# A change to a kernel

A Trainium2 kernel in Tile. Each change is traced through the code before it is run; then its result is given, and at the end why.

## The inputs

From the reference program:

~~~python
kernel_name = 'mk_xattn_ffn_d2_seqx_r8_22d154'
~~~

The reference program's inputs, by name, type and shape:

~~~text
x: float32 [32, 56, 256]
ctx_2048: float32 [32, 1500, 256]
mask_BxS2_bk0: bool [32, 1500]
L0_xattn_decay: float32 []
L0_xattn_W_in: float32 [256, 256]
L0_xattn_b_in: float32 [256]
L0_xattn_W_out: float32 [256, 256]
L0_xattn_b_out: float32 [256]
L0_xattn_gamma: float32 [256]
L0_xattn_beta: float32 [256]
L0_ffn_gate_w: float32 [16, 256]
L0_ffn_w_gate: float32 [16, 176, 256]
L0_ffn_w_up: float32 [16, 176, 256]
L0_ffn_w_down: float32 [16, 256, 176]
L1_ffn_gate_w: float32 [2, 256]
L1_ffn_w_gate: float32 [2, 1024, 256]
L1_ffn_w_up: float32 [2, 1024, 256]
L1_ffn_w_down: float32 [2, 256, 1024]
~~~

## The kernel

This version passes the check below. Parts that the changes do not touch are left out, as marked.

~~~python
from contextlib import ExitStack
import concourse.bass as bass
import concourse.tile as tile
from concourse import mybir
from concourse.masks import make_identity
# ... lines 6 to 11 stand in the diff
AX = mybir.AxisListType
ET = mybir.EngineType
PSUM = bass.MemoryType.PSUM
DRAM = bass.MemoryType.DRAM
P = 128
B, S, D, T = 32, 56, 256, 1500
KD = D // P
NP = B // 2
TOK = 2 * S
NM, JM = 3, 4
NCH = NM * JM
TS = (T - P * JM) // (NM - 1)
TD = P * JM - TS
Q = 32
NE = D // Q
CW = NCH * D
NRING, NXTRA = 5, 4
E0, F0, K0 = 16, 176, 6
E1, F1 = 2, 1024
NQ1 = 4
NU1 = E1 * NQ1
# ... lines 33 to 39 stand in the diff
NB0 = (B * S * K0 + E0 * (P - 1)) // P
NY1 = 3
NB1 = B * S // P + 1
WP = 2 * D + 2
EPS = 1e-5
BIG = 1e30
GONE = -3e38
JW = 3
WIN = P * JW
LATE = T - WIN
SPAN = 2048
FAR = 1 << 17
ISC = 1.0 / 16.0
@with_exitstack
def xattn_ffn_kernel(
    ctx: ExitStack,
    tc: tile.TileContext,
    x: bass.AP,
    cx: bass.AP,
# ... lines 59 to 62 left out
    w_out: bass.AP,
    b_out: bass.AP,
    gamma: bass.AP,
    beta: bass.AP,
    gw0: bass.AP,
    wg0: bass.AP,
    wu0: bass.AP,
    wd0: bass.AP,
    gw1: bass.AP,
    wg1: bass.AP,
    wu1: bass.AP,
    wd1: bass.AP,
    out: bass.AP,
):
    nc = tc.nc
    V, A, PE, G = nc.vector, nc.scalar, nc.tensor, nc.gpsimd
    const = ctx.enter_context(tc.tile_pool(name="const", bufs=1))
    small = ctx.enter_context(tc.tile_pool(name="small", bufs=4))
    at2 = ctx.enter_context(tc.tile_pool(name="at2", bufs=2))
# ... lines 82 to 87 stand in the diff
    cxf = cx.rearrange("b t d -> (b t) d")
    ident = const.tile([P, P], F32, name="ident")
    make_identity(nc, ident)
    ones = const.tile([P, P], F32, name="ones")
    G.memset(ones, 1.0)
    before = const.tile([P, P], F32, name="before")
    G.memset(before, 1.0)
    G.affine_select(
        out=before, in_=before, compare_op=ALU.is_gt, fill=0.0,
        base=0, pattern=[[1, P]], channel_multiplier=-1,
    )
    eps = const.tile([P, 1], F32, name="eps")
    G.memset(eps, EPS)
    valid = const.tile([P, 1], F32, name="valid")
    V.tensor_reduce(
        valid, ident.rearrange("p (h s) -> p h s", s=64)[:, :, 0:S], AX.XY, ALU.add
    )
    row = const.tile([P, 1], F32, name="row")
    V.tensor_reduce(row, before, AX.X, ALU.add)
# ... lines 107 to 112 left out
    V.tensor_scalar(far, valid, -float(FAR), float(FAR - 1), ALU.mult, ALU.add)
    e16 = const.tile([P, E0], F32, name="e16")
    V.tensor_tensor_scan(e16, ones[:, 0:E0], ones[:, 0:E0], -1.0, ALU.mult, ALU.add)
    ids = const.tile([P, NP], F32, name="ids")
    V.tensor_scalar(ids, e16, float(P), row, ALU.mult, ALU.add)
    i128 = const.tile([1, NB1], F32, name="i128")
# ... lines 119 to 121 left out
    V.tensor_scalar(i128, i128, float(P), None, ALU.mult)
    xr = const.tile([P, NP, D], F32, name="xr")
    G.memset(xr, 0.0)
    gw0_sb = const.tile([P, KD, E0], F32, name="gw0_sb")
    gw1_sb = const.tile([P, KD, E1], F32, name="gw1_sb")
    sel = const.tile([P, NP, E0], F32, name="sel")
    pos = const.tile([P, NP, E0], F32, name="pos")
    lvl = const.tile([P, NP, E0], F32, name="lvl")
    idx = const.tile([P, NB0], I32, name="idx")
    ei = const.tile([1, P], I32, name="ei")
# ... lines 132 to 137 stand in the diff
    slots = [ring[:, i, :].rearrange("p (j d) -> p j d", d=D) for i in range(NRING)]
    def load_ctx(b, c):
        nc.sync.dma_start(
            out=c.rearrange("p (m j) d -> p m (j d)", j=JM),
            in_=bass.AP(cx.tensor, b * T * D, [[JM * D, P], [TS * D, NM], [1, JM * D]]),
        )
    def start_of(b):
        return nc.sync.value_load(starts[0:1, b : b + 1], min_val=0, max_val=LATE)
    def window(p, h):
        j = (2 * p + h) % 4 * JW
        return slots[p // 2 if p < 8 else p // 2 + 1][:, j : j + JW, :]
    def load_window(b):
        nc.sync.dma_start(
            out=window(b // 2, b % 2).rearrange("p j d -> p (j d)"),
            in_=cxf[bass.ds(start_of(b) + b * T, WIN), :].rearrange("(p j) d -> p (j d)", j=JW),
        )
    def stats(src):
        st = small.tile([P, 6], F32, tag="st", name="st")
        mv = small.tile([P, 4], F32, tag="mv", name="mv")
        V.bn_stats(out=st, in_=src)
        V.bn_aggr(out=mv[:, 0:2], in_=st)
        return mv
    def inverse_root(dst, var):
        A.activation(dst, var, AF.Ln, bias=eps)
        A.activation(dst, dst, AF.Exp, scale=-0.5)
    def turned_rows(pool, ps, tag, xn):
        tp = ps.tile([P, 512], F32, tag=tag, name="tp")
# ... lines 165 to 182 left out
    def w0_down_pieces():
        half = E0 // 2
        for e in range(half):
            for c in range(2):
                r = 0
                while r < H0:
# ... lines 189 to 192 left out
                    yield lambda r=r, n=n, e=e, o=o, f=f, k=k: nc.sync.dma_start(
# ... lines 194 to 197 left out
    with tc.tile_pool(name="p1", bufs=1) as p1, tc.tile_pool(name="p3", bufs=3) as p3, tc.tile_pool(
        name="xn", bufs=4
    ) as xnp, tc.tile_pool(name="z", bufs=4) as zp, tc.tile_pool(name="p1_ps", bufs=5, space=PSUM) as ps, tc.tile_pool(
        name="p1_acc", bufs=2, space=PSUM
    ) as psa, tc.tile_pool(name="p1_own", bufs=1, space=PSUM) as pso, ExitStack() as p1x:
# ... lines 203 to 249 left out
        cr = ps.tile([P, 512], F32, tag="ps", name="cr")
# ... lines 251 to 258 left out
        cf = ps.tile([P, 512], F32, tag="ps", name="cf")
# ... lines 260 to 291 left out
            wp = ps.tile([P, 512], F32, tag="ps", name="wp")
# ... lines 293 to 299 left out
            wp = ps.tile([P, 512], F32, tag="ps", name="wp")
# ... lines 301 to 308 left out
        cp = ps.tile([P, 512], F32, tag="ps", name="cp")
# ... lines 310 to 313 left out
        vp = ps.tile([P, 512], F32, tag="ps", name="vp")
        for e in range(KD):
            PE.matmul(
                vp[:, 0:D], lhsT=bcol[:, e : e + 1].to_broadcast([P, P]), rhs=wout_sb[:, e, :],
# ... lines 318 to 321 left out
        A.copy(cvec, vp[0:1, 0:D])
# ... lines 323 to 326 left out
        V.tensor_copy(t3[:, 1:2], lower)
        V.memset(t3[:, 2:3], 1.0)
        takes = p1.tile([3, P], F32, name="takes")
        tk = ps.tile([P, 512], F32, tag="ps", name="tk")
        PE.transpose(tk[0:3, 0:P], t3, ident)
# ... lines 332 to 337 stand in the diff
        iota = p1.tile([P, P], F32, name="iota")
        V.tensor_tensor_scan(iota, ones, ones, 0.0, ALU.mult, ALU.add)
        i99 = p2.tile([P, 2, NB0], F32, name="i99")
        V.tensor_scalar(i99[:, 0, :], iota[:, 0:NB0], -float(NOT), None, ALU.add)
        om = p2.tile([P, 4], F32, name="om")
        V.tensor_reduce(
            om[:, 1:2], ident.rearrange("p (g o l) -> p g o l", o=2, l=NLP)[:, :, 1, :], AX.XY,
            ALU.add,
        )
        V.tensor_scalar(om[:, 0:1], om[:, 1:2], -1.0, 1.0, ALU.mult, ALU.add)
        for o in range(2):
            V.tensor_scalar(om[:, 2 + o : 3 + o], om[:, o : o + 1], 0.5, -0.5, ALU.mult, ALU.add)
        for o in (1, 0):
# ... lines 351 to 357 stand in the diff
        V.tensor_scalar(row1, row, 1.0, None, ALU.add)
        base0 = p1.tile([P, E0], F32, name="base0")
        V.memset(base0, 0.0)
        zc = {}
        st = p1.tile([P, NP, 6], F32, name="sts")
        mva = p1.tile([P, NP, 2], F32, name="mva")
        rsa = p1.tile([P, NP], F32, name="rsa")
        def first_stats(o):
            for p in range(o, o + 4):
                V.bn_stats(out=st[:, p, :], in_=xr[:, p, :])
                V.bn_aggr(out=mva[:, p, :], in_=st[:, p, :])
            inverse_root(rsa[:, o : o + 4], mva[:, o : o + 4, 1])
        def first_rows(o):
            for p in range(o, o + 2):
                zc[p] = zp.tile([P, D], F32, tag="z", name="z")
                G.tensor_scalar(
                    zc[p], xr[:, p, :], mva[:, p, 0:1], rsa[:, p : p + 1],
                    ALU.subtract, ALU.mult,
# ... lines 376 to 381 left out
        def sum_in_columns(p):
            sp = ps.tile([P, 512], F32, tag="ps", name="sp")
# ... lines 384 to 394 left out
            sT = ps.tile([P, 512], F32, tag="ps", name="sT")
# ... lines 396 to 402 left out
            bp = ps.tile([P, 512], F32, tag="ps", name="bp")
            PE.matmul(bp[:, 0:D], lhsT=takes, rhs=sm, start=True, stop=True)
            keep(p, bp=bp)
        def first_norm(p):
            V.tensor_tensor(zc[p], zc[p], pend[p]["bp"][:, 0:D], ALU.add)
            mv = stats(zc[p])
            inverse_root(mv[:, 2:3], mv[:, 1:2])
            keep(p, mv=mv)
        def residual(p):
            mv = pend[p]["mv"]
# ... lines 413 to 417 left out
        def second_root(p):
            mv = pend[p]["mv"]
            inverse_root(mv[:, 2:3], mv[:, 1:2])
        def second_norm(p):
            mv = pend[p]["mv"]
            xn = xnp.tile([P, D], F32, tag="xn", name="xn")
# ... lines 424 to 431 left out
        def gate(p):
            lp = ps.tile([P, 512], F32, tag="ps", name="lp")
# ... lines 434 to 454 left out
            rk = ps.tile([P, 512], F32, tag="ps", name="rk")
# ... lines 456 to 462 left out
        def places(p):
# ... lines 464 to 468 left out
            off = small.tile([P, E0], F32, tag="off", name="off")
            V.scalar_tensor_tensor(
                off, lvl[:, p, :], -float(P), pos[:, p, :], ALU.mult, ALU.add
            )
            V.scalar_tensor_tensor(off, off, 1.0, sel[:, p, :], ALU.add, ALU.mult)
            v = vals[:, p % 2]
            V.tensor_tensor(
                v[:, :, 0, :], e16.unsqueeze(1).to_broadcast([P, E0, NLP]),
                lvl[:, p, :].unsqueeze(2).to_broadcast([P, E0, NLP]), ALU.is_equal,
            )
            V.reciprocal(nm[:, 1:2], nm[:, 1:2])
            V.scalar_tensor_tensor(
                v[:, :, 1, :], v[:, :, 0, :], nm[:, 1:2],
                pr.unsqueeze(2).to_broadcast([P, E0, NLP]), ALU.mult, ALU.mult,
            )
            A.activation(v[:, :, 0, :], v[:, :, 0, :], AF.Copy, scale=ids[:, p : p + 1])
# ... lines 485 to 491 stand in the diff
                off[:, 0:n].unsqueeze(2).to_broadcast([P, n, P]), ALU.is_equal,
            )
            for i in range(n, NE):
                G.tensor_scalar(oh[:, i, :], iota, off[:, i : i + 1], None, ALU.is_equal)
            pend[p].setdefault("hots", []).append(oh)
        def busy(n):
            for _ in range(n):
                d = psa.tile([P, 512], F32, tag="acc", name="d")
                PE.matmul(
                    d, lhsT=ident, rhs=slots[B % NRING][:, 0:2, :].rearrange("p j d -> p (j d)"),
                    start=True, stop=True,
                )
        def sorted_in(p, h=None):
            t = pend[p]
            for e in range(E0) if h is None else range(NE * h, NE * h + NE):
                c, g = divmod(e, 4)
                PE.matmul(
                    owned[Q * g : Q * g + Q, c, :],
                    lhsT=vals[:, p % 2, e].rearrange("p o l -> p (o l)"),
# ... lines 511 to 528 left out
        V.tensor_tensor_reduce(
            out=seen, in0=at_t, in1=mrow, scale=1.0, scalar=0.0, op0=ALU.mult, op1=ALU.max,
            accum_out=ends[:, 0:1],
        )
        V.tensor_scalar(at_t, at_t, -1.0, float(SPAN + 1), ALU.mult, ALU.add)
        V.tensor_tensor_reduce(
            out=seen, in0=at_t, in1=mrow, scale=1.0, scalar=0.0, op0=ALU.mult, op1=ALU.max,
            accum_out=ends[:, 1:2],
# ... lines 537 to 630 left out
        bp = ps.tile([P, 512], F32, tag="ps", name="bp")
# ... lines 632 to 653 left out
        bl = ps.tile([P, 512], F32, tag="ps", name="bl")
# ... lines 655 to 660 left out
        ex = p2.tile([P, 1], F32, name="ex")
# ... lines 662 to 668 left out
        ep = ps.tile([P, 512], F32, tag="ps", name="ep")
# ... lines 670 to 674 left out
    def expert_blocks(nb, nq, f, w, ei, wk, ptr, pgu, pht, py, rows_of, done, ahead, wgt=None, side=None):
# ... lines 676 to 680 left out
        xT, at, hs, hT, y = {}, {}, {}, {}, {}
# ... lines 682 to 701 left out
        def turn(i, u):
            tp = pht.tile([P, 512], F32, tag="ht", name="tp")
            a = hs.pop((i, u))
            for c in range(2):
                PE.transpose(tp[0:h, c * P : (c + 1) * P], a[:, c * h : (c + 1) * h], ident)
            hT[i, u] = wk.tile([h, 2 * P], F32, tag="hT", name="hT")
            V.tensor_copy(hT[i, u], tp[0:h, 0 : 2 * P])
        def down(i, u):
# ... lines 710 to 718 left out
            if u == nq - 1:
                done(i, y.pop(i))
        xb = {i: rows_of(i) for i in range(min(ahead, nb))}
        xT[0] = turned_rows(wk, ptr, "tr", xb.pop(0))
        if side:
            side(-1)
        for t in range(len(units) + 2):
            if t < len(units):
                gate_up(*units[t])
            if 0 <= t - 1 < len(units):
                turn(*units[t - 1])
            if t < len(units) and units[t][1] == nq // 2 and units[t][0] + 1 < nb:
                i = units[t][0] + 1
                if i + ahead - 1 < nb:
                    xb[i + ahead - 1] = rows_of(i + ahead - 1)
                xT[i] = turned_rows(wk, ptr, "tr", xb.pop(i))
            if t >= 2:
                down(*units[t - 2])
            if side:
# ... lines 738 to 769 stand in the diff
        yield lambda: V.tensor_scalar(i, v.bitcast(I32), 1, None, ALU.logical_shift_right)
        yield lambda: V.tensor_scalar(i, i, -1.0, float(0x5F3759DF), ALU.mult, ALU.add)
        c = small.tile([P, 1], F32, tag="nw", name="c")
        for _ in range(3):
# ... lines 774 to 823 stand in the diff
    with tc.manual_schedule(
# ... lines 825 to 831 stand in the diff
    ) as pht, tc.tile_pool(name="f0_y", bufs=2, space=PSUM) as py:
        zrow = rt.tile([P, WP], F32, name="zrow")
        G.memset(zrow, 0.0)
        G.memset(zrow[:, WP - 1 : WP], float(FAR))
        def rows_of(i):
            xb = xbp.tile([P, D], F32, tag="xb", name="xb")
            G.indirect_dma_start(
                out=xb, out_offset=None, in_=xn0,
                in_offset=bass.IndirectOffsetOnAxis(ap=idx[:, i : i + 1], axis=0),
            )
            return xb
        def done(i, y):
            yb = wk.tile([P, D], F32, tag="yb", name="yb")
            A.copy(yb, y[:, 0:D])
            nc.sync.dma_start(out=ys0[i * P : (i + 1) * P, :], in_=yb)
        ra = rt.tile([P, NP, E0], F32, name="ra")
        rt1 = rt.tile([P, NP, E0], F32, name="rt1")
        t8s = rt.tile([P, NP, 8], F32, name="t8s")
        def ways(a, b):
            n = b - a
            q = slice(a, b)
            def over(t):
                return t.unsqueeze(1).to_broadcast([P, n, E0])
            for l in range(levels_of(b - 1)):
                yield lambda l=l: V.scalar_tensor_tensor(
                    rt1[:, q] if l else ra[:, q], lvl[:, q], float(l), over(slot[:, l, :]),
                    ALU.is_equal, ALU.mult,
                )
                if l:
                    yield lambda: V.tensor_tensor(ra[:, q], ra[:, q], rt1[:, q], ALU.add)
            yield lambda: V.tensor_tensor(ra[:, q], ra[:, q], lvl[:, q], ALU.subtract)
            yield lambda: V.scalar_tensor_tensor(
                ra[:, q], ra[:, q], float(P), pos[:, q], ALU.mult, ALU.add
            )
            yield lambda: V.scalar_tensor_tensor(
                ra[:, q], ra[:, q], 1.0 - P, sel[:, q], ALU.add, ALU.mult
            )
# ... lines 869 to 880 stand in the diff
            for k in range(KD):
                PE.matmul(
                    gdp[:, k * P : (k + 1) * P], lhsT=gcol[:, k : k + 1].to_broadcast([P, P]),
                    rhs=ident, start=True, stop=True,
                )
# ... lines 886 to 894 stand in the diff
                        next_ = ways_.pop(0)
# ... lines 896 to 941 stand in the diff
    def load_w1():
        for m, w in ((0, wg1), (1, wu1)):
            for k in range(KD):
                nc.sync.dma_start(
                    out=w1_sb[:, :, (2 * k + m) * fq : (2 * k + m + 1) * fq],
                    in_=w[:, k, :].rearrange("p (e f) -> p e f", f=fq),
                )
        nc.sync.dma_start(
            out=w1_sb[:, :, 2 * KD * fq : W1].rearrange("p e (c d) -> p e c d", d=D),
            in_=wd1.rearrange("p (e c) d -> p e c d", c=2),
        )
    so = ctx.enter_context(tc.tile_pool(name="so", bufs=1))
# ... lines 954 to 1019 stand in the diff
            op = po.tile([P, 512], F32, tag="op", name="op")
            for j in range(JW):
                for h in range(2):
                    PE.matmul(
                        op[64 * h : 64 * h + 64, 0:D],
                        lhsT=pT[:, j, 64 * h : 64 * h + 64], rhs=window(p, h)[:, j, :],
                        start=(j == 0), stop=(j == JW - 1),
                    )
            return op
        GP = 4
        dd = so.tile([P, NP], F32, name="dd")
        cum = so.tile([P, GP + 1, E1], F32, name="cum")
        G.memset(cum, 0.0)
        pay = {}
        def sort_rows(p, op, nb):
            pay[p] = payp.tile([P, WP], F32, tag="pay", name="pay")
# ... lines 1036 to 1045 stand in the diff
                gx, pay[p][:, 0:D], 1.0, gd, ALU.mult, ALU.mult, accum_out=dd[:, p : p + 1]
            )
        def sort_four(o):
            d = dd[:, o : o + GP]
            s = small.tile([P, GP, E1], F32, tag="s1", name="s1")
            V.tensor_scalar(s[:, :, 0], d, 0.0, valid, ALU.is_ge, ALU.mult)
            V.tensor_scalar(s[:, :, 1], s[:, :, 0], valid, None, ALU.subtract)
            w = small.tile([P, GP], F32, tag="w1", name="w1")
            V.scalar_tensor_tensor(w, d, -1.0, d, ALU.mult, ALU.min)
            A.activation(w, w, AF.Exp)
            V.tensor_scalar(w, w, 1.0, None, ALU.add)
            V.reciprocal(w, w)
            for i in range(GP):
                V.tensor_tensor(cum[:, i + 1, :], cum[:, i, :], s[:, i, :], ALU.add)
                A.copy(pay[o + i][:, 2 * D : 2 * D + 1], w[:, i : i + 1])
            return s
        def sort_rank(s, ps, tag):
            rk = ps.tile([P, 512], F32, tag=tag, name="rk")
# ... lines 1064 to 1095 left out
        def order_of_blocks():
            n0 = ppt.tile([P, 512], F32, tag="pt", name="n0")
# ... lines 1098 to 1100 left out
            V.scalar_tensor_tensor(
                blk1[:, 0:NY1], blk1[:, 0:NY1], fr[:, 0:1], ones[:, 0:NY1], ALU.is_le, ALU.mult,
                accum_out=fr[:, 1:2],
# ... lines 1104 to 1113 left out
            V.tensor_scalar(idx1, blk1, float(P), row, ALU.mult, ALU.add)
            V.tensor_scalar(
                e1i[:, 0:NY1], e16[0:1, 0:NY1], fr[0:1, 1:2], float(NQ1 * W1), ALU.is_ge, ALU.mult
            )
        def experts_of_rest(ps, tag):
            n0 = ps.tile([P, 512], F32, tag=tag, name="n0")
            PE.matmul(n0[0:1, 0:1], lhsT=ones[:, 0:1], rhs=cum[:, 0, 0:1], start=True, stop=True)
            V.tensor_copy(fr[0:1, 0:1], n0[0:1, 0:1])
            late = blk1[0:1, NY1:NB1]
            V.tensor_scalar(late, late, float(P), fr[0:1, 0:1], ALU.mult, ALU.is_ge)
            V.tensor_scalar(e1i[:, NY1:NB1], late, float(NQ1 * W1), None, ALU.mult)
        def rows_of1(i, pool, tag):
            xb1[i] = pool.tile([P, WP], F32, tag=tag, name="xb1")
            g = G.indirect_dma_start(
                out=xb1[i], out_offset=None, in_=xs1,
                in_offset=bass.IndirectOffsetOnAxis(ap=idx1[:, i : i + 1], axis=0),
            )
            if i < NY1:
# ... lines 1132 to 1198 stand in the diff
        name="f1_ht", bufs=2, space=PSUM
    ) as pht, tc.tile_pool(name="f1_y", bufs=2, space=PSUM) as py:
# ... lines 1201 to 1207 stand in the diff
            if t == 1:
                sort_place(*four[0], sort_rank(four.pop()[1], ptr, "tr"))
            if t == 2:
                experts_of_rest(ptr, "tr")
            i = t // NQ1 + 2
            if t % NQ1 == 1 and i >= NY1 and i < NB1:
                rows_of1(i, wk, "xb1")
        def done1(i, y):
            xb = xb1.pop(i)
            ti = wk.tile([P, 1], I32, tag="ti", name="ti")
            V.tensor_copy(ti, xb[:, WP - 1 : WP])
# ... lines 1219 to 1222 left out
            loose("out", G.indirect_dma_start(
                out=of, out_offset=bass.IndirectOffsetOnAxis(ap=ti[:, 0:1], axis=0),
                in_=ob, in_offset=None, bounds_check=B * S - 1, oob_is_err=False,
            ))
        expert_blocks(
            NB1, NQ1, F1, w1_sb.rearrange("p e w -> p (e w)"), e1i,
            wk, ptr, pgu, pht, py, lambda i: xb1[i][:, 0:D], done1, 1, None, side1,
        )
    with tc.If(nc.values_load(bad[0:1, 0:1], min_val=0, max_val=1)), tc.tile_pool(
        name="g", bufs=2
    ) as gp, tc.tile_pool(name="g1", bufs=1) as g1, tc.tile_pool(
        name="g_tr", bufs=2, space=PSUM
    ) as ptr, tc.tile_pool(name="g_gu", bufs=2, space=PSUM) as pgu, tc.tile_pool(
        name="g_y", bufs=1, space=PSUM
    ) as py:
        def normal(src):
            mv = stats(src)
            inverse_root(mv[:, 2:3], mv[:, 1:2])
            xn = gp.tile([P, D], F32, tag="xn", name="xn")
            V.tensor_scalar(xn, src, mv[:, 0:1], mv[:, 2:3], ALU.subtract, ALU.mult)
            return xn
        for p in range(NP):
            mu = g1.tile([P, T], U8, tag="mu", name="mu")
# ... lines 1246 to 1251 stand in the diff
            V.tensor_scalar(mf, mu, BIG, -BIG, ALU.mult, ALU.add)
            rows = [(c, min(P, T - c * P)) for c in range(NCH)]
            cs = []
            for h in range(2):
                c_ = g1.tile([P, NCH, D], F32, tag=f"c{h}", name="c_")
# ... lines 1257 to 1264 left out
                cs.append(c_)
                for c, n in rows:
                    tp = ptr.tile([P, 512], F32, tag="tr", name="tp")
                    for k in range(KD):
                        PE.transpose(
                            tp[:, k * P : k * P + n], c_[0:n, c, k * P : (k + 1) * P], ident[0:n, 0:n]
# ... lines 1271 to 1274 left out
                    sp = pgu.tile([P, 512], F32, tag="gu", name="sp")
                    half = slice(64 * h, 64 * h + 64)
# ... lines 1277 to 1284 left out
            mx = small.tile([P, 5], F32, tag="mx", name="mx")
            nb = small.tile([P, 3], F32, tag="nb", name="nb")
# ... lines 1287 to 1294 left out
            for c, n in rows:
                tp = ptr.tile([P, 512], F32, tag="tr", name="tp")
                PE.transpose(tp[0:n, 0:P], sc[:, c * P : c * P + n], ident)
                pT = gp.tile([P, P], F32, tag="pT", name="pT")
                A.copy(pT[0:n], tp[0:n, 0:P])
                for h in range(2):
                    half = slice(64 * h, 64 * h + 64)
# ... lines 1302 to 1307 left out
            xn = normal(x2)
# ... lines 1309 to 1321 left out
            for u in range(NU1):
# ... lines 1323 to 1334 left out
                tp = ptr.tile([P, 512], F32, tag="tr", name="tp")
# ... lines 1336 to 1351 left out
def kernel(**inputs):
# ... lines 1353 to 1382 left out
    for name, v in feeds:
        v = np.ascontiguousarray(v)
        arrays[f"in_{name}"] = v
        args.append(
            nc.dram_tensor(
# ... lines 1388 to 1390 left out
    args.append(nc.dram_tensor("out_0", (B, S, D), F32, kind="ExternalOutput").ap())
# ... lines 1392 to 1395 left out
~~~

## The check

Each version is built for the chip and then run in the instruction-level simulator with its race detector on. The run must end, and the outputs must be finite and agree with the reference within bounds. A version can fail by a data race, a semaphore race, a deadlock, NaN or inf, wrong values, a read of memory that it has not written, or a refusal by the build. The simulator fills memory that was never written with NaN and refuses most reads of bytes that still belong to an earlier tile. Tile gives a tile its slot at its first write; tiles of one tag take their slots in the order in which the code first writes them, while other ready work may be reordered; a deadlock over slots is found when the kernel is built. The race detector takes semaphore waits and drains, with what follows from them, as order. Queue order serves between TensorE's matmuls and transposes, except in the row-tile case below; on another engine it does not order a compute instruction's write after an earlier compute instruction's read, whatever the distance. It also counts as data races, when nothing orders them, two engines on one PSUM bank and 32-partition quadrant, reads included; two matmuls from different row tiles of one tiling mode into one bank and quadrant; and two Pool instructions in which different Q7 cores both read or both write the same 16 partitions, the cores being counted from each operand's start partition. A wait on an engine's compute instruction covers its earlier compute instructions. Most reads of SBUF or PSUM bytes last written under another tensor's name are refused, padding included.

## Change 1, to the kernel above

~~~diff
--- before.py
+++ after.py
@@ -6,6 +6,7 @@
 from concourse._compat import with_exitstack
 F32 = mybir.dt.float32
 U8 = mybir.dt.uint8
+BF16 = mybir.dt.bfloat16
 I32 = mybir.dt.int32
 AF = mybir.ActivationFunctionType
 ALU = mybir.AluOpType
@@ -33,7 +34,6 @@
 H0 = F0 // 2
 W0 = 2 * KD * F0 + 2 * D
 W1 = 2 * KD * (F1 // NQ1) + 2 * D
-NE0 = 5
 NL = B * S // P
 NLP = Q // 2
 NOT = 4 * P
@@ -82,6 +82,7 @@
     dram = ctx.enter_context(tc.tile_pool(name="scratch", bufs=1, space=DRAM))
     ctx.enter_context(tc.manual_schedule(engines={ET.PE, ET.DVE, ET.Activation, ET.SP}))
     xn0 = dram.tile([NP * P, D], F32, name="xn0")
+    xr0 = dram.tile([NP * P, D], F32, name="xr0")
     ys0 = dram.tile([NB0 * P, D], F32, name="ys0")
     xs1 = dram.tile([NB1 * P, WP], F32, name="xs1")
     of = out.rearrange("b s d -> (b s) d")
@@ -132,6 +133,12 @@
     wgt = const.tile([P, NB0], F32, name="wgt")
     slot = const.tile([P, NL, E0], F32, name="slot")
     back = const.tile([P, NP, K0], I32, name="back")
+    early = const.tile([P, NP, K0], I32, name="early")
+    terms = const.tile([P, WIN], BF16, name="terms")
+    G.memset(terms, 0.0)
+    pick = const.tile([P, B], BF16, name="pick")
+    V.tensor_copy(pick, ident[:, 0:B])
+    mvq = const.tile([P, NP, 4], F32, name="mvq")
     starts = const.tile([1, B], I32, name="starts")
     bad = const.tile([1, 1], I32, name="bad")
     ring = const.tile([P, NRING, CW], F32, name="ring")
@@ -332,6 +339,7 @@
         V.tensor_copy(takes, tk[0:3, 0:P])
         p0.close()
         p2 = p1x.enter_context(tc.tile_pool(name="p2", bufs=1))
+        ohp = p1x.enter_context(tc.tile_pool(name="oh", bufs=2))
         lev = p2.tile([P, NL, E0], F32, name="lev")
         for l in range(NL):
             G.memset(lev[:, l, :], float(l * P))
@@ -351,7 +359,7 @@
             V.tensor_scalar(
                 i99[:, o, :], i99[:, 0, :], om[:, o : o + 1], om[:, 2 + o : 3 + o], ALU.mult, ALU.add
             )
-        vals = at2.tile([P, NE * P], F32, tag="xn", bufs=1, name="vals")
+        vals = p2.tile([P, NE * P], F32, name="vals")
         vals = vals.rearrange("p (i e o l) -> p i e o l", i=2, e=E0, o=2)
         owned = pso.tile([P, 4, P], F32, name="owned")
         row1 = p2.tile([P, 1], F32, name="row1")
@@ -485,7 +493,7 @@
             keep(p, off=off)
         def ones_at(p, h):
             off = pend[p]["off"][:, NE * h : NE * h + NE]
-            oh = at2.tile([P, NE, P], F32, tag="xq", name="oh")
+            oh = ohp.tile([P, NE, P], F32, tag="oh", name="oh")
             n = NE // 2 if h and p < NP - 1 else NE
             V.tensor_tensor(
                 oh[:, 0:n], iota.unsqueeze(1).to_broadcast([P, n, P]),
@@ -738,32 +746,22 @@
                 side(t)
     def levels_of(p):
         return (TOK * (p + 1) - 1) // P + 1
-    def results(pool, p, n, i):
-        g = pool.tile([P, K0 // 2, D], F32, tag="g", name="g")
-        for k in range(K0 // 2):
-            G.indirect_dma_start(
-                out=g[:, k, :], out_offset=None, in_=ys0[0 : n * P, :],
-                in_offset=bass.IndirectOffsetOnAxis(
-                    ap=back[:, p, 3 * i + k : 3 * i + k + 1], axis=0
-                ),
-            )
+    def blocks_by(p):
+        rows = -(-TOK * (p + 1) * K0 * 7 // (E0 * 6))
+        return E0 * (-(-rows // P))
+    soon = [p for p in range(NP) if blocks_by(p) <= NB0 - E0]
+    NS = len(soon)
+    def result(pool, p, k, n, at):
+        g = pool.tile([P, D], F32, tag="g", name="g")
+        G.indirect_dma_start(
+            out=g, out_offset=None, in_=ys0[0 : n * P, :],
+            in_offset=bass.IndirectOffsetOnAxis(ap=at[:, p, k : k + 1], axis=0),
+        )
         return g
-    def added(p, g):
-        G.tensor_tensor(g[0], g[0], g[1], ALU.add)
-        G.tensor_tensor(g[0][:, 0, :], g[0][:, 0, :], g[0][:, 1, :], ALU.add)
-        G.tensor_tensor(g[0][:, 0, :], g[0][:, 0, :], g[0][:, 2, :], ALU.add)
-        G.tensor_tensor(xr[:, p, :], xr[:, p, :], g[0][:, 0, :], ALU.add)
-    def half_added(p, g, on):
-        for k in (1, 2):
-            on.tensor_tensor(g[:, 0, :], g[:, 0, :], g[:, k, :], ALU.add)
-        on.tensor_tensor(xr[:, p, :], xr[:, p, :], g[:, 0, :], ALU.add)
-    def stats1(src):
-        mv = stats(src)
-        V.tensor_scalar(mv[:, 3:4], mv[:, 0:1], -1.0, None, ALU.mult)
-        return mv
-    def roots(mv):
-        inverse_root(mv[:, 2:3], mv[:, 1:2])
-        A.activation(mv[:, 3:4], mv[:, 3:4], AF.Copy, scale=mv[:, 2:3])
+    def stats_into(mv, src):
+        st = small.tile([P, 6], F32, tag="st", name="st")
+        V.bn_stats(out=st, in_=src)
+        V.bn_aggr(out=mv[:, 0:2], in_=st)
     def roots_by_steps(mv):
         v, y, i = mv[:, 1:2], mv[:, 2:3], mv[:, 2:3].bitcast(I32)
         yield lambda: V.tensor_scalar(v, v, EPS, None, ALU.add)
@@ -774,50 +772,40 @@
             yield lambda: V.tensor_scalar(c, y, y, v, ALU.mult, ALU.mult)
             yield lambda: V.tensor_scalar(c, c, -0.5, 1.5, ALU.mult, ALU.add)
             yield lambda: V.tensor_scalar(y, y, c, None, ALU.mult)
-        yield lambda: V.tensor_scalar(mv[:, 3:4], mv[:, 3:4], y, None, ALU.mult)
+        yield lambda: V.scalar_tensor_tensor(
+            mv[:, 3:4], mv[:, 0:1], -1.0, y, ALU.mult, ALU.mult
+        )
+    def roots_of(a, b):
+        inverse_root(mvq[:, a:b, 2], mvq[:, a:b, 1])
+        V.scalar_tensor_tensor(
+            mvq[:, a:b, 3], mvq[:, a:b, 0], -1.0, mvq[:, a:b, 2], ALU.mult, ALU.mult
+        )
     def normed(dst, src, mv):
         A.activation(dst, src, AF.Identity, bias=mv[:, 3:4], scale=mv[:, 2:3])
-    def query_rows(p, mv):
-        xn = at2.tile([P, NE * P], F32, tag="xn", bufs=1, name="xn")
-        normed(
-            xn.rearrange("p (e a q) -> p e a q", a=4, q=Q),
-            xr[:, p, :].rearrange("p (e q) -> p e q", q=Q).unsqueeze(2).to_broadcast([P, NE, 4, Q]),
-            mv,
-        )
+    def query_rows(p, pool):
+        xn = pool.tile([P, D], F32, tag="xq_n", bufs=2, name="xn")
+        normed(xn, xr[:, p, :], mvq[:, p])
         return xn
-    def queries(pool, ps, tag, xn, half, xq=None):
-        if xq is None:
-            xq = pool.tile([P, NE, P], F32, tag="xq", name="xq")
+    def queries(p, pool, ps, tag, xn):
         tp = ps.tile([P, 512], F32, tag=tag, name="tp")
-        for i in range(NE // 2):
-            e = NE // 2 * half + i
+        for k in range(KD):
+            PE.transpose(tp[:, k * P : (k + 1) * P], xn[:, k * P : (k + 1) * P], ident)
+        xqs[p] = pool.tile([P, KD, P], F32, tag="xq", bufs=2, name="xq")
+        A.activation(
+            xqs[p].rearrange("p k c -> p (k c)"), tp[:, 0:D], AF.Copy, scale=ISC
+        )
+    def turn(p, i, ps, tag, on):
+        h, k = divmod(i, KD)
+        tp = ps.tile([P, 512], F32, tag=tag, name="tp")
+        for j in range(JW):
             PE.transpose(
-                tp[:, i * P : (i + 1) * P],
-                xn[:, e * P : e * P + P], ident,
-            )
-        A.copy(xq[:, NE // 2 * half : NE // 2 * (half + 1), :].rearrange("p e c -> p (e c)"), tp)
-        return xq
-    mvq, xqs = {}, {}
-    mus, cTs = {}, {}
-    def mask_terms(p):
-        mus[p] = at2.tile([P, WIN], U8, tag="mu", bufs=3, name="mu")
-        for h in range(2):
-            nc.sync.dma_start(
-                out=mus[p][64 * h : 64 * h + 64, :],
-                in_=mask[2 * p + h, bass.ds(start_of(2 * p + h), WIN)].partition_broadcast(64),
-            )
-    def turn(p, pool=None):
-        if pool:
-            cT = pool.tile([P, 2 * JW, NE, Q], F32, tag="cT", bufs=2, name="cT")
-        else:
-            n = 2 * JW * p
-            cT = slots[4][:, n : n + 2 * JW, :].rearrange("p j (e q) -> p j e q", q=Q)
-        j = 2 * JW * (p % 2)
-        V.transpose(
-            out=cT.rearrange("p j e q -> p j (e q)"),
-            in_=slots[p // 2 if p < 8 else p // 2 + 1][:, j : j + 2 * JW, :],
-        )
-        cTs[p] = cT
+                tp[:, j * P : (j + 1) * P], window(p, h)[:, j, k * P : (k + 1) * P], ident
+            )
+        on(cTs[p][:, h, k, :], tp[:, 0:WIN])
+    xqs, cTs = {}, {}
+    cpool = slots[4].rearrange("p j d -> p (j d)").rearrange(
+        "p (i h k t) -> p i h k t", i=2, h=2, k=KD
+    )
     gd = at2.tile([P, D], F32, bufs=1, name="gd")
     toks = at2.tile([P, NP], F32, bufs=1, name="toks")
     far1 = at2.tile([P, 1], F32, bufs=1, name="far1")
@@ -825,7 +813,7 @@
         engines={ET.PE, ET.DVE, ET.Activation, ET.SP, ET.Pool}
     ), tc.tile_pool(name="f0", bufs=3) as wk, tc.tile_pool(name="f0r", bufs=1) as rt, tc.tile_pool(
         name="f0x", bufs=5
-    ) as xbp, tc.tile_pool(name="res0", bufs=2) as resp, tc.tile_pool(
+    ) as xbp, tc.tile_pool(name="res0", bufs=6) as resp, tc.tile_pool(
         name="f0_tr", bufs=2, space=PSUM
     ) as ptr, tc.tile_pool(name="f0_gu", bufs=2, space=PSUM) as pgu, tc.tile_pool(
         name="f0_ht", bufs=2, space=PSUM
@@ -869,12 +857,19 @@
             for p in range(a, b):
                 yield lambda p=p: V.max(out=t8s[:, p, :], in_=ra[:, p, :])
             yield lambda: V.tensor_scalar(
-                back[:, q], t8s[:, q, 0:K0], -1.0, 0.0, ALU.add, ALU.max
-            )
-        gs = {}
-        ways_ = [f for a, b in ((0, NE0), (NE0, NP)) for f in ways(a, b)]
-        mvs, steps = {}, {}
+                t8s[:, q, 0:K0], t8s[:, q, 0:K0], -1.0, 0.0, ALU.add, ALU.max
+            )
+            yield lambda: V.tensor_copy(back[:, q], t8s[:, q, 0:K0])
+            for n_ in sorted({blocks_by(p) for p in soon if a <= p < b}):
+                ps_ = [p for p in soon if a <= p < b and blocks_by(p) == n_]
+                yield lambda g=slice(ps_[0], ps_[-1] + 1), n_=n_: V.tensor_scalar(
+                    early[:, g], t8s[:, g, 0:K0], float(n_ * P - 1), None, ALU.min
+                )
+        ways_ = [f for a, b in ((0, 4), (4, NP)) for f in ways(a, b)]
+        steps = {}
+        xns = {}
         gcol = rt.tile([P, KD], F32, name="gcol")
+        wrow = rt.tile([B, WIN], U8, name="wrow")
         def for_second_sort():
             V.tensor_tensor(gcol, gw1_sb[:, :, 0], gw1_sb[:, :, 1], ALU.subtract)
             gdp = ptr.tile([P, 512], F32, tag="tr", name="gdp")
@@ -886,9 +881,32 @@
             V.tensor_copy(gd, gdp[:, 0:D])
             V.tensor_scalar(toks, e16, float(TOK), tok, ALU.mult, ALU.add)
             V.tensor_scalar(far1, far, 1.0, None, ALU.add)
+        def late_or_bad():
+            V.tensor_tensor(
+                t8s[:, 0:NS, 0:K0], t8s[:, 0:NS, 0:K0], early[:, 0:NS], ALU.subtract
+            )
+            V.tensor_reduce(gcol[:, 0:1], t8s[:, 0:NS, 0:K0], AX.XY, ALU.max)
+            lp = ptr.tile([P, 512], F32, tag="tr", name="lp")
+            PE.transpose(lp[0:1, 0:P], gcol[:, 0:1], ident)
+            V.tensor_reduce(t8s[0:1, 0, 0:1], lp[0:1, 0:P], AX.X, ALU.max)
+            V.tensor_scalar(bad, t8s[0:1, 0, 0:1], 0.0, bad, ALU.is_gt, ALU.max)
+        todo = [(blocks_by(p) + 4, p, k) for p in soon for k in range(K0)]
+        sums = []
+        def summed(t, n):
+            for _ in range(n):
+                if sums and sums[0][0] <= t:
+                    _, p, k, g = sums.pop(0)
+                    V.tensor_tensor(xr[:, p, :], xr[:, p, :], g, ALU.add)
+                    if k == K0 - 1:
+                        stats_into(mvq[:, p], xr[:, p, :])
+                        if p < 2:
+                            steps[p] = list(roots_by_steps(mvq[:, p]))
+                            xns[t + 8] = p
         def side(t):
             if t == NB0 - 4:
                 for_second_sort()
+            if t == NB0 - 5:
+                late_or_bad()
             if t > 1:
                 for _ in range(3):
                     if ways_:
@@ -896,46 +914,47 @@
                         next_()
             if 0 < t <= B // 2:
                 load_window(t - 1)
-            if t in (18, 19):
-                turn(t - 18)
-            if NB0 - 3 <= t < NB0:
-                mask_terms(t - NB0 + 3)
+            if t == B // 2 + 1:
+                nc.sync.dma_start(
+                    out=xr0.rearrange("(p r) d -> r p d", r=P), in_=xr,
+                )
+            if 0 < t - B // 2 - 1 <= B:
+                b = t - B // 2 - 2
+                nc.sync.dma_start(
+                    out=wrow[b : b + 1, :], in_=mask[b : b + 1, bass.ds(start_of(b), WIN)]
+                )
+            if t == 56:
+                G.tensor_scalar(terms[0:B], wrow, BIG, -BIG, ALU.mult, ALU.add)
+            if 60 <= t < 68:
+                p, i = divmod(t - 60, 4)
+                if i == 0:
+                    cTs[p] = cpool[:, p]
+                turn(p, i, ptr, "tr", V.tensor_copy if i % 2 else A.copy)
             if t % 3 == 0 and 0 < t - 3 * NRING <= NB1:
                 j = t - 3 * NRING
                 nc.sync.dma_start(
                     out=xs1.rearrange("(p j) d -> p j d", j=NB1)[:, j - 3 : j, :],
                     in_=zrow.unsqueeze(1).to_broadcast([P, 3, WP]),
                 )
-            for p in range(NE0):
-                t0 = E0 * levels_of(p) + 4
-                if t in (t0, t0 + 2):
-                    gs.setdefault(p, []).append(
-                        results(resp, p, E0 * levels_of(p), (t - t0) // 2)
-                    )
-                if t == t0 + 8:
-                    added(p, gs.pop(p))
-                if p >= 3:
-                    continue
-                if t == t0 + 14:
-                    mvq[p] = stats1(xr[:, p, :])
-                if p >= 2:
-                    continue
-                if t == t0 + 15:
-                    steps[p] = list(roots_by_steps(mvq[p]))
+            summed(t, 2)
+            for _ in range(1 if t < NB0 - 5 else 2):
+                if todo and todo[0][0] <= t:
+                    _, p, k = todo.pop(0)
+                    sums.append((t + 4, p, k, result(resp, p, k, blocks_by(p), early)))
+            for p in list(steps):
                 for _ in range(4):
-                    if steps.get(p):
+                    if steps[p]:
                         steps[p].pop(0)()
-                if t == t0 + 20:
-                    mvs[p] = query_rows(p, mvq[p])
-                if t == t0 + 21:
-                    xqs[p] = queries(at2, ptr, "tr", mvs[p], 0)
-                if t == t0 + 22:
-                    queries(at2, ptr, "tr", mvs[p], 1, xqs[p])
+            if t in xns:
+                p = xns[t]
+                xns[t] = query_rows(p, rt)
+                queries(p, at2, ptr, "tr", xns[t])
         expert_blocks(
             NB0, 1, F0, w0_sb.rearrange("p e w -> p (e w)"), ei,
             wk, ptr, pgu, pht, py, rows_of, done, 4, wgt, side,
         )
-        assert not ways_
+        assert not ways_ and not todo
+        summed(NB0 + 9, len(sums))
     w0p.close()
     w1_sb = ring[:, 0:4, :].rearrange("p s (u w) -> p (s u) w", w=W1)
     fq = F1 // NQ1
@@ -954,66 +973,54 @@
     payp = ctx.enter_context(tc.tile_pool(name="pay", bufs=7))
     with tc.manual_schedule(
         engines={ET.PE, ET.DVE, ET.Activation, ET.SP, ET.Pool}
-    ), tc.tile_pool(name="at", bufs=1) as at, tc.tile_pool(name="res1", bufs=2) as resp, tc.tile_pool(
+    ), tc.tile_pool(name="at", bufs=2) as at, tc.tile_pool(name="ex", bufs=1) as ex, tc.tile_pool(
+        name="res1", bufs=6
+    ) as resp, tc.tile_pool(name="at_x", bufs=4, space=PSUM) as px, tc.tile_pool(
         name="at_sc", bufs=1, space=PSUM
-    ) as psc, tc.tile_pool(name="at_pt", bufs=3, space=PSUM) as ppt, tc.tile_pool(
+    ) as psc, tc.tile_pool(name="at_pt", bufs=2, space=PSUM) as ppt, tc.tile_pool(
         name="at_o", bufs=1, space=PSUM
     ) as po:
         for i in range(NXTRA):
-            c = at.tile([P, NCH, D], F32, name=f"extra{i}")
-            slots.append(c)
-        nbig = at.tile([P, 1], F32, name="nbig")
-        G.memset(nbig, -BIG)
+            slots.append(ex.tile([P, NCH, D], F32, name=f"extra{i}"))
+        A.preload_act_table_set("natural_log_exp_and_others")
         gap = so.tile([1, 1], F32, name="gap")
-        A.preload_act_table_set("natural_log_exp_and_others")
         for b in range(B // 2, B):
             load_window(b)
-        def mask_added(p):
-            mf = at.tile([P, JW, P], F32, tag="mf", bufs=2, name="mf")
-            A.activation(
-                mf, mus.pop(p).rearrange("c (p j) -> c j p", j=JW), AF.Identity, scale=BIG, bias=nbig
-            )
-            return mf
-        def scores(cT, xq):
-            sps = psc.tile([P, 4, 512], F32, tag="sp", name="sp")
-            for e in range(NE):
-                for h in range(2):
-                    for a in range(4):
-                        PE.matmul(
-                            sps[64 * h : 64 * h + 64, a, 0 : Q * JW],
-                            lhsT=xq[Q * a : Q * a + Q, e, 64 * h : 64 * h + 64],
-                            rhs=cT[Q * a : Q * a + Q, JW * h : JW * h + JW, e, :],
-                            start=(e == 0), stop=(e == NE - 1),
-                        )
+        def scores(p):
+            sps = psc.tile([P, 512], F32, tag="sp", name="sp")
+            cT, xq = cTs.pop(p), xqs.pop(p)
+            halves = [(h, slice(64 * h, 64 * h + 64)) for h in range(2)]
+            for h, r in halves:
+                b = 2 * p + h
+                PE.matmul(
+                    sps[r, 0:WIN], lhsT=pick[:, b : b + 1].to_broadcast([P, 64]),
+                    rhs=terms.rearrange("b (q j) -> b j q", j=JW), start=True, stop=False,
+                )
+            for k in range(KD):
+                for h, r in halves:
+                    PE.matmul(
+                        sps[r, 0:WIN], lhsT=xq[:, k, r], rhs=cT[:, h, k, :],
+                        start=False, stop=(k == KD - 1),
+                    )
             return sps
-        def masked(sps, mf):
-            sc = at.tile([P, JW, P], F32, tag="sc", bufs=2, name="sc")
-            mx = small.tile([P, 5], F32, tag="mx", name="mx")
-            for j in range(JW):
-                V.tensor_tensor_reduce(
-                    out=sc[:, j, :].rearrange("p (a q) -> p a q", q=Q),
-                    in0=sps[:, :, Q * j : Q * j + Q],
-                    in1=mf[:, j, :].rearrange("p (a q) -> p a q", q=Q), scale=1.0,
-                    scalar=-3.0e38, op0=ALU.add, op1=ALU.max, accum_out=mx[:, j : j + 1],
-                )
-            V.tensor_reduce(mx[:, 4:5], mx[:, 0:JW], AX.X, ALU.max)
-            return sc, mx
-        def softmax(sc, mx):
-            nb = small.tile([P, 3], F32, tag="nb", name="nb")
-            V.tensor_scalar(nb[:, 0:1], mx[:, 4:5], -ISC, None, ALU.mult)
-            sf = sc.rearrange("p j q -> p (j q)")
-            A.activation(sf, sf, AF.Exp, bias=nb[:, 0:1], scale=ISC, accum_out=nb[:, 1:2])
+        def highest(sps):
+            nb = small.tile([P, 4], F32, tag="nb", name="nb")
+            V.tensor_reduce(nb[:, 0:1], sps[:, 0:WIN], AX.X, ALU.max, negate=True)
             return nb
-        def inverse(mx, nb):
+        def softmax(sps, nb):
+            sc = at.tile([P, WIN], F32, tag="sc", name="sc")
+            A.activation(sc, sps[:, 0:WIN], AF.Exp, bias=nb[:, 0:1], accum_out=nb[:, 1:2])
+            return sc
+        def inverse(nb):
             V.reciprocal(nb[:, 1:2], nb[:, 1:2])
             V.scalar_tensor_tensor(
-                nb[:, 2:3], mx[:, 4:5], -0.5 * BIG, nb[:, 1:2], ALU.is_gt, ALU.mult
+                nb[:, 2:3], nb[:, 0:1], 0.5 * BIG, nb[:, 1:2], ALU.is_lt, ALU.mult
             )
         def turned(sc):
-            pT = at.tile([P, JW, P], F32, tag="pT", bufs=2, name="pT")
+            pT = at.tile([P, JW, P], F32, tag="pT", name="pT")
             tp = ppt.tile([P, 512], F32, tag="pt", name="tp")
             for j in range(JW):
-                PE.transpose(tp[:, j * P : (j + 1) * P], sc[:, j, :], ident)
+                PE.transpose(tp[:, j * P : (j + 1) * P], sc[:, j * P : (j + 1) * P], ident)
             A.copy(pT.rearrange("p j c -> p (j c)"), tp[:, 0:WIN])
             return pT
         def attend(p, pT):
@@ -1036,10 +1043,15 @@
             V.scalar_tensor_tensor(
                 pay[p][:, D : 2 * D], op[:, 0:D], nb[:, 2:3], xr[:, p, :], ALU.mult, ALU.add
             )
-            return stats1(pay[p][:, D : 2 * D])
+            G.tensor_copy(pay[p][:, WP - 1 : WP], toks[:, p : p + 1])
+            return stats(pay[p][:, D : 2 * D])
+        def sort_root(mv):
+            inverse_root(mv[:, 2:3], mv[:, 1:2])
         def sort_norm(p, mv):
-            normed(pay[p][:, 0:D], pay[p][:, D : 2 * D], mv)
-            A.copy(pay[p][:, WP - 1 : WP], toks[:, p : p + 1])
+            V.tensor_scalar(
+                pay[p][:, 0:D], pay[p][:, D : 2 * D], mv[:, 0:1], mv[:, 2:3],
+                ALU.subtract, ALU.mult,
+            )
         def sort_gate(p):
             gx = so.tile([P, D], F32, tag="gx", name="gx")
             V.scalar_tensor_tensor(
@@ -1132,67 +1144,68 @@
                 tc.add_to_no_dep_group("xs1", g.ins)
         def apart():
             G.memset(gap, 0.0)
-        def results_until(p):
-            while sent[0] < due[min(p, NP - 1)]:
-                results(*queue[sent[0]])
-                sent[0] += 1
-        mfs = {0: mask_added(0)}
-        mvs, four, late = {}, [], []
+        def into_sums(p, k, g):
+            G.tensor_tensor(xr[:, p, :], xr[:, p, :], g, ALU.add)
+        roots_of(2, NS)
+        todo = [(p, k) for p in range(NS, NP) for k in range(K0)]
+        due = [2 * len(todo) * (r + 1) // (2 * (NP - 6)) for r in range(NP - 6)]
+        sums = []
+        xns = {p: query_rows(p, at) for p in (2, 3)}
+        mvs, four = {}, []
         held = None
         for p in range(NP + 1):
             if p == NP - 1:
                 order_of_blocks()
-            if p + 2 < NP:
-                roots(mvq[p + 2])
+            if p == NP - 5:
+                roots_of(NS, NP)
             if p - 2 in mvs:
-                roots(mvs[p - 2])
-            if p + 2 < NP:
-                xn = query_rows(p + 2, mvq.pop(p + 2))
-            if p + 3 < NP:
-                mask_terms(p + 3)
+                sort_root(mvs[p - 2])
+            if p < NP:
+                sps = scores(p)
+            if held:
+                op = attend(held[0], held[1])
             if p - 2 in mvs:
                 sort_norm(p - 2, mvs.pop(p - 2))
+                sort_gate(p - 2)
             if p < NP:
-                sps = scores(cTs.pop(p), xqs.pop(p))
-                sc, mx = masked(sps, mfs.pop(p))
-                nb = softmax(sc, mx)
-                if p + 2 < NP:
-                    turn(p + 2, at)
-                inverse(mx, nb)
+                nb = highest(sps)
+                sc = softmax(sps, nb)
             if held:
-                op = attend(held[0], held[1])
                 mvs[held[0]] = sort_rows(held[0], op, held[2])
                 if held[0] == 7:
                     load_w1()
                 held = None
-            for i in range(2):
-                if p + NE0 < NP:
-                    fresh = results(resp, p + NE0, NB0, i)
-                if late:
-                    half_added(*late.pop())
-                if p + NE0 < NP:
-                    late.append((p + NE0, fresh, V if i else G))
-            if p + 3 < NP:
-                mvq[p + 3] = stats1(xr[:, p + 3, :])
             if p + 2 < NP:
-                xqs[p + 2] = queries(at2, ppt, "pt", xn, 0)
-                queries(at2, ppt, "pt", xn, 1, xqs[p + 2])
+                queries(p + 2, at, px, "x", xns.pop(p + 2))
+                cTs[p + 2] = at.tile([P, 2, KD, WIN], F32, tag="cT", name="cT")
+                for i in range(2 * KD):
+                    turn(p + 2, i, px, "x", V.tensor_copy if i % 2 == 0 else A.copy)
+                    if i == 0:
+                        inverse(nb)
+            elif p < NP:
+                inverse(nb)
             if four:
                 sort_place(*four[0], sort_rank(four.pop()[1], ppt, "pt"))
-            if 0 <= p - 2 < NP:
-                sort_gate(p - 2)
-                if (p - 2) % GP == GP - 1:
-                    o = p - 2 - GP + 1
-                    four.append((o, sort_four(o)))
+            if 0 <= p - 2 and (p - 2) % GP == GP - 1:
+                o = p - 2 - GP + 1
+                four.append((o, sort_four(o)))
             if p < NP:
                 held = (p, turned(sc), nb)
-            if p + 1 < NP:
-                mfs[p + 1] = mask_added(p + 1)
+            if p + 4 < NP:
+                xns[p + 4] = query_rows(p + 4, at)
+            for s in sums:
+                into_sums(*s)
+                if s[1] == K0 - 1:
+                    stats_into(mvq[:, s[0]], xr[:, s[0], :])
+            sums = []
+            while todo and p < len(due) and len(todo) > 18 - due[p]:
+                a, k = todo.pop(0)
+                sums.append((a, k, result(resp, a, k, NB0, back)))
             if p == NP - 1:
                 for i in range(NY1):
                     apart()
                     rows_of1(i, payp, "pay")
-        assert not four
+        assert not four and not todo and not sums
     with tc.tile_pool(name="f1", bufs=3) as wk, tc.tile_pool(
         name="f1_tr", bufs=2, space=PSUM
     ) as ptr, tc.tile_pool(name="f1_gu", bufs=2, space=PSUM) as pgu, tc.tile_pool(
@@ -1201,7 +1214,7 @@
         last = NP - GP
         def side1(t):
             if t == -1:
-                roots(mvs[NP - 1])
+                sort_root(mvs[NP - 1])
                 sort_norm(NP - 1, mvs.pop(NP - 1))
                 sort_gate(NP - 1)
                 four.append((last, sort_four(last)))
@@ -1246,6 +1259,10 @@
             nc.sync.dma_start(
                 out=mu, in_=bass.AP(mask.tensor, 2 * p * T, [[T, 2], [0, 64], [1, T]])
             )
+            nc.sync.dma_start(out=xr[:, p, :], in_=xr0[p * P : (p + 1) * P, :])
+            for k in range(K0):
+                g_ = result(gp, p, k, NB0, back)
+                V.tensor_tensor(xr[:, p, :], xr[:, p, :], g_, ALU.add)
             xT = turned_rows(gp, ptr, "tr", normal(xr[:, p, :]))
             sc = g1.tile([P, T], F32, tag="sc", name="sc")
             mf = g1.tile([P, T], F32, tag="mf", name="mf")
~~~

### Trace

1. The diff in order, without judgement.
 - Constants and DRAM: `BF16` in, `NE0` out, DRAM tile `xr0`.
 - Const tiles: `early`, `terms` (memset 0), `pick` (copied from `ident`), `mvq` [P, 16, 4].
 - `vals` moves to `p2`, and `oh` moves to pool `oh` with 2 buffers.
 - Helpers: `blocks_by`, `soon`, `NS`, `result`, `stats_into`, `roots_of`, `query_rows`, `queries`, and a `turn` through PE into `cpool` on `slots[4]`.
 - The f0 phase: `res0` has 6 buffers, clipped indices go to `early`, and `late_or_bad`, `summed`, the `xr0` store, `wrow` loads and `terms` are added.
 - The attention phase: pools `at`, `ex`, `res1`, `at_x`; mask terms enter by a bf16 matmul; a new order of roots, query rows and sums.
 - `side1` calls `sort_root`. The fallback reloads `xr` and adds six results.

2. Constants. NB0 = (10752 + 2032) // 128 = 99. `blocks_by(p)` has rows = 49(p+1). This gives 16 blocks for p 0–1, 32 for p 2–4, 48 for p 5–6, 64 for p 7–9 and 80 for p 10–12. For p = 13, rows = 686, so 96 blocks. The bound NB0 - E0 is 83, so `soon` is 0..12 and NS = 13.

3. Are the clipped indices ready before the gathers? `ways(0, 4)` has 18 steps and `ways(4, 16)` has 48, at three per turn from t = 2. They end at t = 7 and t = 23. Gathers start at t = 20 for p = 0 and not before 36 for p = 2 and up. At t = 20 block 18 has gone through `down`, and the gather needs blocks 0..15. At t = 86 the p = 10 gather needs 0..79 and block 84 is down. This closes.

4. Does `res0` with 6 slots lock up? One gather per turn has at most 5 tiles alive. From t = 94 there are two per turn. At t = 96, pending tiles are one from 93 and two each from 94 and 95, so the second new one is the seventh. Pool waits for the sum of the tile from 93, traced at t = 97. That DVE work needs no later Pool instruction, because the last `rows_of` (block 98) is issued at t = 94. There is no cycle. `todo` is 78 long and empties at t = 98, so the assert holds.

5. The PSUM count in attention is `at_x` 4, `at_sc` 1, `at_pt` 2, `at_o` 1, which is 8 banks. The f0 phase keeps 2+2+2+2 = 8.

6. `cpool`: 12 × 256 = 3072 = 2 × 2 × 2 × 384, which fits. Windows 0..15 use slots 0..3, so slot 4 is apart from them. `turn` puts key q·3+j at column j·128+q, and `terms.rearrange("b (q j) -> b j q", j=JW)` gives the same order.

7. The mask matmul. `wrow` rows 0..31 are loaded at t = 18..49 and used at t = 56; `terms` rows 32..127 are zero from the memset. Values are 0 or -1e30 in bf16, all finite, so zeros in `pick` add nothing. Both operands are bf16. Does one half's `start=True` clear the other half? Halves lie on partitions 0–63 and 64–127, and the Trainium skill's "PSUM — Partial Sum Buffer" limits the clear to the quadrants written. This closes.

8. `late_or_bad` at t = 94 writes `gcol[:, 0:1]`, and `for_second_sort` rewrites `gcol` at t = 95, so order is kept by tile dependencies. `bad` is an int32 pointer scalar; "VectorE: DVE Perf Modes" allows any 1-, 2- or 4-byte dtype. The first write of `bad` is in lines left out.

9. Payload tiles: group o..o+3 is placed at iteration o+6, after `sort_rows(o+5)`, with six alive of 7. At the end, 12, 13, 14, three `xb1` and then 15 make seven. This fits.

10. Who writes each column of `mvq` before `normed` reads `bias=mv[:, 3:4], scale=mv[:, 2:3]`? Columns 0 and 1 come from `stats_into`. For p = 0 and 1, `roots_by_steps` writes columns 2 and 3: the sums end at t = 29 and 35, the 13 or so steps take four turns, and the rows are used at 37 and 43. For p = 2..12, `roots_of(2, NS)` runs before the attention loop; p = 2 and 3 are used directly after it.

11. For p = 13..15 the only writer is `if p == NP - 5: roots_of(NS, NP)`, at iteration 11. The reader is `if p + 4 < NP: xns[p + 4] = query_rows(p + 4, at)`. First trip: p = 0 reads row 4, already rooted. Middle trip: p = 8 reads row 12, rooted. At p = 9 it reads row 13, two iterations before `roots_of(13, 16)`. At p = 10 it reads row 14, one before. At p = 11 it reads row 15, after the roots at the top of that iteration.

12. Could another line fill `mvq[:, 13, 2:4]` earlier? The statistics for 13 come in iteration 4: `due` is 1, 3, 5, 7, ..., so its sixth gather is issued at p = 3 and added at p = 4. `stats_into` writes `mv[:, 0:2]` only. `mvq` has no memset, and no printed line gives it another writer. It is a fresh const tile that lives throughout, so those bytes are never written before iteration 9.

13. Could the scheduler move `roots_of` ahead? The read is traced before the write, so tracking makes the write wait for the read, and Activation and DVE are under `manual_schedule`. The order is fixed: ACT reads the unwritten scale and bias for `xn` of pair 13. The values are NaN fill.

14. Remaining places. `sort_norm` and `sort_gate` follow `sort_root` for the same pair. The fallback gathers from complete `ys0`, with `xr0` stored at t = 17 before the first sum at t = 24. `res1` holds at most two live groups of two. No fault is seen there.

15. Weighing. The read of `mvq[:, 13, 2:4]` at iteration 9 is met on every schedule, and no race, lock or space fault is established before it. It is a read of bytes never written, so an unwritten read is the forecast, with NaN as the nearest other label.

Verdict before the run: it reads memory that it has not written, or goes out of bounds (chance of passing: 4 in 100).

### Result

The version read memory that it had not written, or went out of bounds.

~~~text
RuntimeError: Attempt to read data for sbuf tensor mvq_119 (id: 32) accessed memory that's uninitialized
~~~

## Trying a fix

Step 11 found it: `mvq_119` (id 32) is the const tile `mvq`, whose columns 2 and 3 for pairs 13 and 14 are read at iterations 9 and 10, before `roots_of(NS, NP)` at 11. The repair roots each late pair at its reader's iteration, since statistics for 15 come only at 10.

~~~diff
--- before.py
+++ after.py
@@ -1157,6 +1157,6 @@
             if p == NP - 1:
                 order_of_blocks()
-            if p == NP - 5:
-                roots_of(NS, NP)
+            if NS <= p + 4 < NP:
+                roots_of(p + 4, p + 5)
             if p - 2 in mvs:
                 sort_root(mvs[p - 2])
~~~

Roots of pairs 13, 14 and 15 are now traced at iterations 9, 10 and 11, ahead of `query_rows`; their statistics come at 4, 7 and 10. One-column slices suit both instructions, and no tile or bank is added. The remaining risk is a fault hidden behind the stop at iteration 9, in the last payload slots, the second experts or the final values. The counts recounted there hold, so passing is more likely. Chance of passing: 80 in 100.

The patched version passed the check.

The passing run confirms that rooting each late pair just before its query rows removes the unwritten read; it was not run on a chip, and it says nothing of other placements. The patch cures the fault and adds no wait beyond the one the data needs. It gives up one batched call for pairs 13 to 15. The roots could also follow `stats_into(mvq[:, s[0]], xr[:, s[0], :])` in the attention loop.

## Why change 1 failed

The deciding rule, that unwritten bytes may as a rule not be read, comes from the stated check. Before the change, `roots(mvq[p + 2])` stood in the same iteration as `query_rows(p + 2, mvq.pop(p + 2))` and ahead of it, so each pair was rooted before its rows were made. A chip would be harmed too (not run): by the code's order ACT would take leftover bytes as scale and bias for the queries of pairs 13 and 14.

The trace in hindsight. Steps 11 and 12 decided it and hold: the one set the reads against the roots, the other closed the remaining writers, and its `due` values 1, 3, 5, 7 recount. The patched version keeps the f0 gathers, the bf16 mask matmul and the payload pool, so those closings held in the simulator. Step 8 left the first write of `bad` to omitted lines, and the verdict did not rest on it.

To carry over. When per-item scale and bias computation is batched into one call inside a pipelined loop, list for each item the iteration of its statistics, of the batched write and of its prefetching read, including the first item of the last batch.
